# A change to a kernel

A Trainium2 kernel in raw Bass. Each change is traced through the code before it is run; then its result is given, and at the end why.

## The inputs

From the reference program:

~~~python
kernel_name = 'mk_hybrid_d1_jaxref_r8_484a71'
~~~

The reference program's inputs, by name, type and shape:

~~~text
L0_attn_a_x: float32 [4, 256, 512]
L0_attn_a_w_attn: float32 [1536, 512]
L0_attn_a_w_proj: float32 [512, 512]
L0_attn_a_adapter_wte: float32 [10, 512]
L0_attn_a_gating: float32 [1]
L0_attn_b_in_proj_w: float32 [18560, 512]
L0_attn_b_conv_w: float32 [10240, 1, 4]
L0_attn_b_conv_b: float32 [10240]
L0_attn_b_dt_bias: float32 [128]
L0_attn_b_A_log: float32 [128]
L0_attn_b_D: float32 [128]
L0_attn_b_norm_w: float32 [8192]
L0_attn_b_out_w: float32 [512, 8192]
L0_ffn_weight: float32 [512, 512]
L0_ffn_bias: float32 [512]
L0_ffn_centroids: float32 [64, 512]
L0_ffn_assignments: int32 [512]
~~~

## The kernel

This version passes the check below. Parts that the changes do not touch are left out, as marked.

~~~python
from contextlib import ExitStack
import numpy as np
import concourse.bass as bass
from concourse import mybir
F32 = mybir.dt.float32
F32R = mybir.dt.float32r
BF16 = mybir.dt.bfloat16
I32 = mybir.dt.int32
ALU = mybir.AluOpType
ACT = mybir.ActivationFunctionType
AX = mybir.AxisListType
P = 128
B, T, C = 4, 256, 512
ROWS = B * T
NT = ROWS // P
KT = C // P
EPS = 1e-5
MASKED = -1e30
HEADS, HD = 32, 16
# ... lines 20 to 23 left out
NCL = 64
# ... lines 25 to 27 left out
PAIRS = MH // 2 // MG
NXT = MH * MP // P
GHEADS = MH // MG
BLK = 3 * P
# ... lines 32 to 36 left out
def layernorm_stats(nc, dve, x, t, stats, mv, s, base):
    dve.bn_stats(stats[:, t, :], x[:, t, :]).then_inc(s["stat"], 1)
    dve.wait_ge(s["stat"], 2 * (base + t) + 1)
    dve.bn_aggr(mv[:, t, :], stats[:, t, :]).then_inc(s["stat"], 1)
def layernorm_rstd(pool, t, mv, mhalf, s, base):
    pool.wait_ge(s["stat"], 2 * (base + t + 1))
    pool.tensor_scalar(mv[:, t, 1:2], mv[:, t, 1:2], EPS, None, ALU.add).then_inc(s["veps"], 1)
    pool.wait_ge(s["veps"], base + t + 1)
    pool.tensor_tensor(mv[:, t, 1:2], mv[:, t, 1:2], mhalf[:, 0:1], ALU.pow).then_inc(s["rstd"], 1)
    pool.wait_ge(s["rstd"], base + t + 1)
# ... lines 47 to 49 left out
def build_layernorm(nc, sh, ctx, tag, bank0, n=NT, into=None, banks=2, xn=None):
    ln = Shared()
    ln.n = n
    ln.stats = ctx.enter_context(nc.sbuf_tensor(tag + "_stats", [P, NT, 6], F32))
    ln.mv = ctx.enter_context(nc.sbuf_tensor(tag + "_mv", [P, NT, 2], F32))
    ln.xn = xn
    if xn is None:
        ln.xn = ctx.enter_context(nc.sbuf_tensor(tag + "_xn", [P, 2, C], F32))
    ln.hi, ln.lo = into or [ctx.enter_context(nc.sbuf_tensor(tag + name, [P, KT, n * P], F32R))
                            for name in ("_xnT_hi", "_xnT_lo")]
    ln.bank0 = bank0
    ln.s = {k: sh.sem(f"{tag}_{k}") for k in ("stat", "veps", "rstd", "shift", "xn", "turned", "hi", "lo")}
# ... lines 62 to 70 left out
    def turn_pe(pe, t):
        pe.wait_ge(ln.s["xn"], t + 1)
        at_least(pe, ln.s["lo"], t + 1 - banks)
        for k in range(KT):
            last = pe.transpose(sh.ps[:, ln.bank0 + t % banks, k * P:(k + 1) * P],
                                ln.xn[:, t % 2, k * P:(k + 1) * P], sh.ident[:, :])
        last.then_inc(ln.s["turned"], 1)
    def place(t):
        return slice((t % ln.n) * P, (t % ln.n + 1) * P)
    def psum(t):
        return sh.ps[:, ln.bank0 + t % banks, :].rearrange("p (k c) -> p k c", k=KT)
    def hi_act(act, t):
        act.wait_ge(ln.s["turned"], t + 1)
        act.copy(ln.hi[:, :, place(t)], psum(t)).then_inc(ln.s["hi"], 1)
    def lo_dve(dve, t):
        dve.wait_ge(ln.s["hi"], t + 1)
        dve.tensor_tensor(ln.lo[:, :, place(t)], psum(t), ln.hi[:, :, place(t)].bitcast(F32),
                          ALU.subtract).then_inc(ln.s["lo"], 1)
    ln.stats_dve, ln.rstd_pool, ln.normalize_act = stats_dve, rstd_pool, normalize_act
    ln.turn_pe, ln.hi_act, ln.lo_dve, ln.place = turn_pe, hi_act, lo_dve, place
    return ln
def three_pass(pe, out, lhs, rhs, tiles=KT, fresh=True):
    for k in range(tiles):
        (lh, ll), (rh, rl) = lhs(k), rhs(k)
        pe.matmul(out, lh, rh, start=(fresh and k == 0), stop=False)
        pe.matmul(out, lh, rl, start=False, stop=False)
        last = pe.matmul(out, ll, rh, start=False, stop=(k == tiles - 1))
    return last
def build_attention(nc, sh, ins):
    with ExitStack() as ctx:
        def sb(name, shape, dt=F32):
            return ctx.enter_context(nc.sbuf_tensor("att_" + name, shape, dt))
        sem = lambda name: sh.sem("att_" + name)
        ps, x = sh.ps, sh.x
# ... lines 105 to 117 left out
        def isb(name, shape, dt=F32):
            return inner.enter_context(nc.sbuf_tensor("att_" + name, shape, dt))
        with inner:
# ... lines 121 to 134 left out
            made, misc = sem("made"), sem("misc_in")
# ... lines 136 to 139 left out
            turned, turn_out = sem("turned"), sem("turn_out")
# ... lines 141 to 155 left out
            def _(sp):
                def load_x(t):
                    sp.dma_start(x[:, t, :], ins["x"][t * P:(t + 1) * P, :]).then_inc(sh.x_arrived[t], 16)
# ... lines 159 to 183 left out
            def _(pool):
# ... lines 185 to 193 left out
                pool.memset(sh.mhalf[:, :], -0.5).then_inc(made, 1)
                pool.memset(sh.ident[:, :], 0.0).then_inc(made, 1)
                pool.memset(sh.zeros[:, :], 0.0).then_inc(made, 1)
                pool.wait_ge(made, 3)
                pool.affine_select(out=sh.ident[:, :], in_=sh.ident[:, :], compare_op=ALU.not_equal, fill=1.0,
                                   base=0, pattern=[[-1, P]], channel_multiplier=1).then_inc(made, 1)
# ... lines 200 to 207 left out
                for t in range(NT):
# ... lines 209 to 212 left out
                    if t == 0:
                        lo_split(8)
                        lo_split(10)
                        pool.affine_select(out=sh.mask_qk[:, :], in_=sh.zeros[:, :], compare_op=ALU.is_ge,
                                           fill=MASKED, base=0, pattern=[[-1, P]], channel_multiplier=1)\
                            .then_inc(made, 1)
                        pool.wait_ge(made, 4)
                        pool.tensor_copy(sh.ident16[:, :], sh.ident[:, :]).then_inc(made, 1)
# ... lines 221 to 234 left out
            def _(act):
                act.dma_start(cos[:, :, :], ins["cos"]).then_inc(misc, 16)
                act.dma_start(sin[:, :, :], ins["sin"]).then_inc(misc, 16)
                act.dma_start(gate[:, :], ins["gating"].partition_broadcast(P)).then_inc(misc, 16)
                def split_hi(n):
                    c, k = chunks[n]
                    act.wait_ge(w_in[n % NRAW], 16 * (n // NRAW + 1))
                    act.copy(wq_hi[:, c, k, :], wq_raw[:, n % NRAW, :]).then_inc(w_hi_done, 1)
# ... lines 243 to 247 left out
                def turn_to(dst, t, which, half):
                    act.wait_ge(turned, 4 * t + 2 * which + half + 1)
# ... lines 250 to 258 left out
                act.dma_start(pre_raw[:, :, 0:NPRE], ins["prefix_T"]).then_inc(misc, 16)
# ... lines 260 to 364 left out
            def _(pe):
# ... lines 366 to 373 left out
                def project(t, c, first, end):
# ... lines 375 to 377 left out
                    if first == 0:
                        if t == 0:
                            wait_lo(pe, KT * (c + 1))
# ... lines 381 to 386 left out
                        if c == 0:
                            pe.wait_ge(ln.s["lo"], t + 1)
# ... lines 389 to 392 left out
                def turn(t, which, half):
# ... lines 394 to 399 left out
                    last.then_inc(turned, 1)
                def scores(u):
                    b, hg = units[u]
                    if u == 0:
                        pe.wait_ge(made, 6)
# ... lines 405 to 427 left out
                pe.wait_ge(made, 4)
                ln.turn_pe(pe, 0)
                for t in range(NT):
# ... lines 431 to 439 left out
                    if t + 1 < NT:
                        ln.turn_pe(pe, t + 1)
# ... lines 442 to 469 left out
                for g in range(HG):
                    last = pe.transpose(ps[:, 0, g * NPRE:(g + 1) * NPRE], ak_rows[:, 4 * g:4 * g + 4, :],
                                        sh.ident[0:NPRE, 0:NPRE])
                last.then_inc(ad_turned, 1)
        probs = sb("probs", [P, 3, 4, BLK])
        yT = sb("yT", [P, 2, HG, T])
        w_raw = sb("wp_raw", [P, 2, C])
        w_hi, w_lo = sb("wp_hi", [P, KT, C], F32R), sb("wp_lo", [P, KT, C], F32R)
# ... lines 478 to 484 left out
        y_hi, y_lo = sb("y_hi", [P, 2, KT, P], F32R), sb("y_lo", [P, 2, KT, P], F32R)
        wp_in = [sem(f"wp_in{k}") for k in range(KT)]
# ... lines 487 to 521 left out
        def _(sp):
            for k in range(KT):
                at_least(sp, wp_lo, k - 1)
                sp.dma_start(w_raw[:, k % 2, :], ins["w_proj_T"][k * P:(k + 1) * P, :]).then_inc(wp_in[k], 16)
        @block.gpsimd
        def _(pool):
# ... lines 528 to 533 left out
            for i in range(NI):
                pool.wait_ge(exped, i + 1)
                for cols in (slice(0, P), slice(T, BLK)):
                    diag = probs[:, i % 3, :, cols]
                    last = pool.affine_select(out=diag, in_=diag, compare_op=ALU.is_ge, fill=0.0, base=0,
                                              pattern=[[0, 4], [1, P]], channel_multiplier=-1)
                last.then_inc(causal, 1)
                if i < KT:
                    split_w(i)
        @block.scalar
        def _(act):
            for i in range(n_steps):
                if i < NI:
                    act.wait_ge(scored2, i + 1)
                    at_least(act, pv, i - 2)
                    act.activation(probs[:, i % 3, :, :], ps[:, 0:4, 0:BLK], ACT.Exp).then_inc(exped, 1)
# ... lines 550 to 555 left out
        def _(dve):
            def bank(n):
                return ps[:, 6 + n % 2, :]
            def run(stage, t):
                n = first_use[(stage, t)]
                dve.wait_ge(aux, n + uses[stage])
                if stage == "m_turn":
                    cols = qT[:, :, t * P:(t + 1) * P]
                    dve.tensor_tensor(cols, cols, bank(n)[:, 0:P].unsqueeze(1).broadcast_to([P, HG, P]),
                                      ALU.add).then_inc(aux_free, 1)
                elif stage == "a_scores":
# ... lines 567 to 572 left out
                elif stage == "a_turn":
# ... lines 574 to 581 left out
                elif stage == "a_values":
# ... lines 583 to 586 left out
                elif stage == "y_turn":
                    half_of = [bank(n + half).rearrange("p (h c) -> p h c", c=SLOT) for half in range(2)]
                    hs = [slice(16 * half, 16 * half + 16) for half in range(2)]
# ... lines 590 to 600 left out
                elif stage == "y_turn2":
                    src = bank(n).rearrange("p (k c) -> p k c", k=KT)
# ... lines 603 to 606 left out
                elif stage == "project":
# ... lines 608 to 610 left out
            for i in range(n_steps):
# ... lines 612 to 615 left out
                if 0 <= j < NI:
                    dve.wait_ge(pv, j + 1)
                    dve.tensor_copy(yT[:, (j // HG) % 2, j % HG, :], ps[:, 4 + j % 2, 0:T]).then_inc(pv_out, 1)
# ... lines 619 to 621 left out
        def _(pe):
            def scores(i):
# ... lines 624 to 627 left out
                for s in range(4):
                    out, r = ps[:, s, :], slice(32 * s, 32 * s + 32)
                    pe.matmul(out[:, 0:T], kT[r, hg, b * T:b * T + P], qT[r, hg, b * T:(b + 1) * T],
                              start=True, stop=False, skip_group_check=True)
                    last = pe.matmul(out[:, T:BLK], kT[r, hg, b * T + P:(b + 1) * T], qT[r, hg, b * T + P:(b + 1) * T],
                              start=False, stop=True, skip_group_check=True)
                last.then_inc(scored2, 1)
            def values(i):
# ... lines 636 to 638 left out
                for s in range(4):
                    out, h = ps[32 * s:32 * s + 32, 4 + i % 2, 0:T], 4 * hg + s
                    pe.matmul(out, v[:, 2 * b, h, :], probs[:, i % 3, s, 0:T], start=True, stop=False)
                    last = pe.matmul(out[:, P:T], v[:, 2 * b + 1, h, :], probs[:, i % 3, s, T:BLK],
                                     start=False, stop=True)
                last.then_inc(pv, 1)
            def run(stage, t):
                n = first_use[(stage, t)]
                b, tb = t // 2, slice((t % 2) * P, (t % 2 + 1) * P)
                if stage == "a_turn":
                    pe.wait_ge(a_exp, t + 1)
                elif stage == "a_values":
                    pe.wait_ge(aux_free, first_use[("a_turn", t)] + 1)
                elif stage == "y_turn":
                    pe.wait_ge(pv_out, HG * (b + 1))
                elif stage == "y_turn2":
                    pe.wait_ge(y_ready, t + 1)
                elif stage == "project":
                    pe.wait_ge(wp_lo, KT)
                    pe.wait_ge(aux_free, first_use[("y_turn2", t)] + 1)
                for part in range(uses[stage]):
                    at_least(pe, aux_free, n + part - 1)
                    out = ps[:, 6 + (n + part) % 2, :]
                    if stage == "m_turn":
                        last = pe.transpose(out[:, 0:P], qmax[:, t, :], sh.ident[:, :])
                    elif stage == "a_scores":
# ... lines 665 to 667 left out
                    elif stage == "a_turn":
                        for g in range(PG):
                            last = pe.transpose(out[0:8 * NPRE, g * P:(g + 1) * P], ea[:, t % 2, 8 * g:8 * g + 8, :],
                                                sh.ident[:, :])
                    elif stage == "a_values":
# ... lines 673 to 675 left out
                    elif stage == "y_turn":
                        for g in range(4):
                            last = pe.transpose(out[:, g * P:(g + 1) * P], yT[:, b % 2, 4 * part + g, tb],
                                                sh.ident[:, :])
                    elif stage == "y_turn2":
                        for k in range(KT):
                            last = pe.transpose(out[:, k * P:(k + 1) * P], y[:, t % 2, 8 * k:8 * k + 8, :],
                                                sh.ident[:, :])
                    elif stage == "project":
                        last = three_pass(pe, out, lambda k: (y_hi[:, t % 2, k, :], y_lo[:, t % 2, k, :]),
# ... lines 686 to 698 left out
                    run(*job)
SOFT = 8
def ffn_parts(nc, sh, ctx, tag, m, ln, logit_banks, dense_banks):
    f = Shared()
# ... lines 703 to 709 stand in the diff
    LAST = 2 * SOFT + 2
    def half_of(h):
        return slice(4 * h, 4 * h + 4)
    def logits_of(h):
        return ps[:, logit_banks[h], 0:4 * NCL].rearrange("p (t c) -> p t c", c=NCL)
    def w_high(act, k):
        act.wait_ge(f.w_in, 16)
        act.copy(m.w_hi[:, k, :], m.w_raw[:, k, :]).then_inc(f.w_hi_done, 1)
    def w_low(engine, k):
# ... lines 719 to 733 stand in the diff
        three_pass(pe, bank, lambda k: (ln.hi[:, k, ln.place(t)], ln.lo[:, k, ln.place(t)]),
                   lambda k: (m.w_hi[:, k, :], m.w_lo[:, k, :]), fresh=False).then_inc(dense, 1)
    def turn_best(pe, h):
        pe.wait_ge(sm, SOFT * h + 6)
        pe.transpose(ps[0:NCL, ln.bank0, h * P:(h + 1) * P], m.best[:, h, :], sh.ident[:, :]).then_inc(best_T, 1)
    def spread_mask(pe):
        pe.wait_ge(sm, LAST)
        pe.matmul(ps[:, ln.bank0 + 1, :], m.chosen, sh.one_hot[:, :], start=True, stop=True).then_inc(mask_ps, 1)
    def exp_half(act, h):
        act.wait_ge(sm, SOFT * h + 2)
        act.activation(m.prob[:, half_of(h), :], m.prob[:, half_of(h), :], ACT.Exp, scale=1.0 / TEMPERATURE)\
           .then_inc(ex, 1)
    def wait_x(engine, t):
        engine.wait_ge(f.x_odd if t % 2 else f.x_even, t // 2 + 1)
    def add_part(engine, t):
        engine.wait_ge(dense_read, t + 1)
        engine.tensor_tensor(x[:, t, :], x[:, t, :], m.part[:, t % 4, :], ALU.add)\
# ... lines 751 to 757 stand in the diff
                          m.row[:, 0, rows].unsqueeze(2).broadcast_to([P, 4, NCL]), ALU.subtract).then_inc(sm, 1)
    def best_half(dve, h):
        rows, prob = half_of(h), m.prob[:, half_of(h), :]
        dve.wait_ge(ex, h + 1)
        dve.tensor_reduce(m.row[:, 1, rows], prob, AX.X, ALU.add).then_inc(sm, 1)
        dve.wait_ge(sm, SOFT * h + 3)
        dve.reciprocal(m.row[:, 2, rows], m.row[:, 1, rows]).then_inc(sm, 1)
        dve.wait_ge(sm, SOFT * h + 4)
        dve.tensor_tensor(prob, prob, m.row[:, 2, rows].unsqueeze(2).broadcast_to([P, 4, NCL]), ALU.mult)\
           .then_inc(sm, 1)
        dve.wait_ge(sm, SOFT * h + 5)
        dve.tensor_reduce(m.best[:, h, :], prob.rearrange("p t c -> p c t"), AX.X, ALU.max).then_inc(sm, 1)
        dve.tensor_reduce(m.row[:, 0, rows], prob, AX.X, ALU.max).then_inc(sm, 1)
        dve.wait_ge(sm, SOFT * h + 7)
        dve.tensor_scalar(m.row[:, 3, rows], m.row[:, 0, rows], THRESHOLD, None, ALU.is_gt).then_inc(sm, 1)
    def cluster_mask(dve):
        dve.wait_ge(best_T, 2)
        dve.tensor_reduce(m.best_c, ps[0:NCL, ln.bank0, 0:2 * P], AX.X, ALU.max).then_inc(sm, 1)
        dve.wait_ge(sm, LAST - 1)
        dve.tensor_scalar(m.chosen, sh.zeros[0:NCL, :], m.best_c[:, 0:1], THRESHOLD, ALU.add, ALU.is_gt)\
           .then_inc(sm, 1)
# ... lines 779 to 781 left out
    def take_dense(dve, t):
        dve.wait_ge(dense, t + 1)
        if t >= 4:
            wait_x(dve, t - 4)
        dve.scalar_tensor_tensor(out=m.part[:, t % 4, :], in0=ps[:, dense_banks[t % len(dense_banks)], :],
                                 scalar=m.row[:, 3, t:t + 1], in1=m.mask, op0=ALU.mult, op1=ALU.mult)\
           .then_inc(dense_read, 1)
    def rows_pool(pool):
# ... lines 790 to 814 stand in the diff
            ln.stats_dve(dve, t)
        for t in range(NT):
            if t + 3 < NT:
# ... lines 818 to 827 stand in the diff
        cluster_mask(dve)
        for t in range(NT):
            take_dense(dve, t)
            if t % 2:
                add_part(dve, t)
    def rows_act(act, between):
        ln.normalize_act(act, 0)
        for t in range(NT):
# ... lines 836 to 844 stand in the diff
    return f
def build_ffn(nc, sh, ins):
    with ExitStack() as ctx:
        def sb(name, shape, dt=F32):
            return ctx.enter_context(nc.sbuf_tensor("ffn1_" + name, shape, dt))
        sem = lambda name: sh.sem("ffn1_" + name)
        m = Shared()
        m.w_raw, m.w_hi, m.w_lo = sb("w_raw", [P, KT, C]), sb("w_hi", [P, KT, C], F32R), sb("w_lo", [P, KT, C], F32R)
        m.prob, m.row, m.best = sb("prob", [P, NT, NCL]), sb("row", [P, 4, NT]), sb("best", [P, 2, NCL])
        m.best_c, m.chosen = sb("best_c", [NCL, 1])[:, :], sb("chosen", [NCL, P], BF16)[:, :]
# ... lines 855 to 861 stand in the diff
        bias_in, bias_done = sem("bias_in"), sem("bias_done")
        ln = build_layernorm(nc, sh, ctx, "ffn1_ln", 6)
        f = ffn_parts(nc, sh, ctx, "ffn1", m, ln, (2, 1), (3, 4, 5, 0, 2))
# ... lines 865 to 876 stand in the diff
            pool.wait_ge(bias_done, 1)
            pool.tensor_copy(sh.two_ones[:, :], two_ones[:, :]).then_inc(bias_done, 1)
            for t in range(4):
                ln.rstd_pool(pool, t)
            pool.wait_ge(c_done, 1)
            pool.tensor_tensor(sh.c_lo[:, :, :], c_raw[:, :, :], sh.c_hi[:, :, :].bitcast(F32), ALU.subtract)\
# ... lines 883 to 890 left out
            pool.affine_select(out=bias[:, :], in_=bias_high[:, :].bitcast(F32), compare_op=ALU.is_ge, fill=0.0,
                               base=0, pattern=[[0, C]], channel_multiplier=-1).then_inc(bias_done, 1)
            ln.rstd_pool(pool, 5)
            pool.affine_select(out=bias_low[:, :], in_=bias_low[:, :], compare_op=ALU.is_ge, fill=0.0,
                               base=-1, pattern=[[0, C]], channel_multiplier=1).then_inc(bias_done, 1)
            pool.wait_ge(bias_done, 6)
            pool.tensor_tensor(sh.bias_parts[:, :], bias[:, :], bias_low[:, :], ALU.add).then_inc(bias_done, 1)
            ln.rstd_pool(pool, 6)
            f.w_low(pool, 0)
            ln.rstd_pool(pool, 7)
# ... lines 901 to 907 stand in the diff
                .then_inc(hot, 1)
            f.rows_pool(pool)
        @block.scalar
        def _(act):
            def between(t):
                if t == 0:
                    act.wait_ge(c_in, 16)
                    act.copy(sh.c_hi[:, :, :], c_raw[:, :, :]).then_inc(c_done, 1)
                if 2 <= t < 2 + KT:
                    f.w_high(act, t - 2)
            f.rows_act(act, between)
# ... lines 919 to 922 left out
        def _(pe):
            def before_mask():
                pe.wait_ge(hot, 2)
            def before_logits():
                pe.wait_ge(c_done, 2)
            def before_dense():
                pe.wait_ge(bias_done, 7)
            f.rows_pe(pe, (), before_logits, before_dense, before_mask)
# ... lines 931 to 949 left out
def build_mixer(nc, sh, ins, out):
    with ExitStack() as ctx:
        def sb(name, shape, dt=F32):
            return ctx.enter_context(nc.sbuf_tensor("mix_" + name, shape, dt))
        sem = lambda name: sh.sem("mix_" + name)
        ps, x = sh.ps, sh.x
        w_stream, wo_stream = ins["w_in_stream"], ins["w_out_T"]
        cum_rows = nc.dram_tensor("cum_rows", (MH, ROWS), F32, kind="Internal").ap()
        xnT_hi = sb("xnT_hi", [P, KT, ROWS], F32R)
        xnT_lo = sb("xnT_lo", [P, KT, ROWS], F32R)
# ... lines 960 to 964 left out
        w_raw = sb("w_raw", [P, RAW, KT * P])
        w_split = sb("w_split", [P, 2, 2, KT, P], F32R)
# ... lines 967 to 978 left out
        with ExitStack() as inner:
            def isb(name, shape, dt=F32):
                return inner.enter_context(nc.sbuf_tensor("mdt_" + name, shape, dt))
            ln = build_layernorm(nc, sh, inner, "mln", 6, into=(xnT_hi, xnT_lo))
            wd_raw, wd_hi, wd_lo = isb("dt_raw", [P, KT, P]), isb("dt_hi", [P, KT, P], F32R), isb("dt_lo", [P, KT, P], F32R)
            head = isb("head", [MH, 3])
            z, e, s1, w2, pl = (isb(n, [MH, ROWS]) for n in ("z", "e", "s1", "w2", "poly"))
            dt, da, cum, ones = (isb(n, [MH, ROWS]) for n in ("dt", "da", "cum", "ones"))
            made, w_in, c_in, w_done = sem("dt_made"), sem("dt_w_in"), sem("dt_c_in"), sem("dt_w_done")
            proj, step, ex, moved = sem("dt_proj"), sem("dt_step"), sem("dt_exp"), sem("dt_moved")
            turned = sem("dt_turned")
# ... lines 990 to 992 left out
            def _(sp):
                sp.dma_start(wd_raw[:, :, :].rearrange("p k c -> p (k c)"), w_stream[0, :, :]).then_inc(w_in, 16)
                sp.dma_start(head[:, 0:1], ins["dt_bias"].unsqueeze(1)).then_inc(c_in, 16)
                sp.dma_start(head[:, 1:2], ins["A_log"].unsqueeze(1)).then_inc(c_in, 16)
                sp.dma_start(consts[:, :, :], ins["consts"]).then_inc(c_in, 16)
                sp.dma_start(lead_w[:, :], ins["lead_w"]).then_inc(c_in, 16)
                sp.dma_start(norm_w[:, :, :], ins["norm_w"]).then_inc(c_in, 16)
                for n in range(1, RAW + 1):
                    sp.dma_start(w_raw[:, n % RAW, :], w_stream[n, :, :]).then_inc(w_arrived[n % RAW], 16)
                sp.wait_ge(c_in, 5 * 16)
# ... lines 1003 to 1006 left out
            def _(pool):
# ... lines 1008 to 1014 left out
                pool.memset(ones[:, :], 1.0).then_inc(made, 1)
# ... lines 1016 to 1018 left out
            def _(act):
                ln.normalize_act(act, 0)
                for t in range(NT):
# ... lines 1022 to 1024 left out
                    if t == 1:
                        act.wait_ge(w_in, 16)
                        act.copy(wd_hi[:, :, :], wd_raw[:, :, :]).then_inc(w_done, 1)
                act.wait_ge(c_in, 5 * 16)
                act.activation(head[:, 2:3], head[:, 1:2], ACT.Exp).then_inc(ex, 1)
                for half in range(2):
                    cols = slice(half * 512, (half + 1) * 512)
                    act.wait_ge(proj, half + 1)
                    act.activation(e[:, cols], ps[:, half, :], ACT.Abs, bias=head[:, 0:1]).then_inc(ex, 1)
                    act.activation(z[:, cols], ps[:, half, :], ACT.Relu, bias=head[:, 0:1]).then_inc(ex, 1)
                act.wait_ge(ex, 5)
                act.activation(e[:, :], e[:, :], ACT.Exp, scale=-1.0).then_inc(ex, 1)
            @block.vector
            def _(dve):
# ... lines 1039 to 1049 left out
                dve.wait_ge(ex, 6)
# ... lines 1051 to 1063 left out
                dve.wait_ge(made, 1)
                for b in range(B):
                    tb = slice(b * T, (b + 1) * T)
                    chained(dve.tensor_tensor_scan(cum[:, tb], ones[:, tb], da[:, tb], 0.0, ALU.mult, ALU.add))
                for n in range(4):
                    dve.wait_ge(turned, n + 1)
# ... lines 1070 to 1073 left out
            def _(pe):
                for t in range(NT):
                    ln.turn_pe(pe, t)
                pe.wait_ge(w_done, 2)
                for half in range(2):
                    pe.wait_ge(ln.s["lo"], 4 * half + 4)
                    cols = slice(half * 512, (half + 1) * 512)
                    three_pass(pe, ps[:, half, :], lambda k: (wd_hi[:, k, :], wd_lo[:, k, :]),
                               lambda k: (xnT_hi[:, k, cols], xnT_lo[:, k, cols])).then_inc(proj, 1)
                pe.wait_ge(ex, 5)
                for n in (1, 2):
                    pe.wait_ge(w_lo_done, n)
                    for half in range(2):
                        cols = slice(half * 512, (half + 1) * 512)
                        three_pass(pe, ps[:, 2 * n - 2 + half, :],
                                   lambda k: (w_hi[:, n % 2, k, :], w_lo[:, n % 2, k, :]),
                                   lambda k: (xnT_hi[:, k, cols], xnT_lo[:, k, cols])).then_inc(projected, 1)
                for n in range(4):
                    pe.wait_ge(step, STEPS)
                    src = (dt, cum)[n // 2]
                    for j in range(4):
                        t = 4 * (n % 2) + j
                        last = pe.transpose(ps[:, 4 + n, j * P:(j + 1) * P], src[:, t * P:(t + 1) * P],
                                            sh.ident[:, :])
                    last.then_inc(turned, 1)
# ... lines 1099 to 1103 left out
        bcT = sb("bcT", [P, 2, ROWS])
        bT, cT = bcT[:, 0, :], bcT[:, 1, :]
        spread = sb("spread", [P, 2, B, BLK])
        cb = sb("cb", [P, B, BLK])
        decay = sb("decay", [P, 2, B, BLK])
        xT = sb("xT", [P, 2, ROWS])
        x_dt = sb("x_dt", [P, NT, P])
        gated = sb("gated", [P, 2, ROWS])
        g_hi, g_lo = sb("g_hi", [P, 4, ROWS], F32R), sb("g_lo", [P, 4, ROWS], F32R)
        square = sb("square", [P, ROWS])
        squares = sb("squares", [P, ROWS])
# ... lines 1115 to 1120 left out
        spread_in = [sem(f"spread_in{a}") for a in range(2)]
# ... lines 1122 to 1131 left out
        m = Shared()
        m.w_raw = flat(bcT[:, :, :], "a t").rearrange("p (k c) -> p k c", c=C)
        m.w_hi = flat(g_hi[:, 0:2, :], "s t").rearrange("p (k c) -> p k c", c=C)
        m.w_lo = flat(w_split[:, :, :, :, :], "h s k c").rearrange("p (k c) -> p k c", c=C)
        m.prob = flat(cb[:, :, :], "b c")[:, 0:NT * NCL].rearrange("p (t c) -> p t c", c=NCL)
# ... lines 1137 to 1142 stand in the diff
        f = ffn_parts(nc, sh, ctx, "ffn2", m, ln, (2, 3), (4, 5, 6, 7, 2))
        block = ctx.enter_context(nc.Block())
        def n_product(g, item):
            return LEAD + len(NEXT) * g + NEXT.index(item)
        def n_conv(g, item):
            return LEAD - 2 + len(CONVS) * g + CONVS.index(item)
        def n_gate(g, k):
            return 1 + PAIRS * g + k - 1
        def bank_of(item):
            return 2 * (NEXT.index(item) % 2)
# ... lines 1153 to 1156 left out
        def n_aux(g, use):
            if isinstance(g, int) and g == 0:
                return LEAD_AUX + AUX_FIRST.index(use)
            return LEAD_AUX + len(AUX_FIRST) - len(AUX) + len(AUX) * g + AUX.index(use)
# ... lines 1161 to 1166 left out
        def aux_of(use):
            return aux_bank(AUX.index(use))
# ... lines 1169 to 1177 left out
        def _(sp):
# ... lines 1179 to 1182 left out
                at_least(sp, wo_lo_done, PAIRS * g + k - 1)
                sp.dma_start(wo_raw[:, k % 2, :], wo_stream[bass.ds(PAIRS * g + k, 1), :, :])\
                    .then_inc(wo_arrived[k % 2], 16)
            def load_spread(g, k, a):
                head = GHEADS * g + 2 * k + a
# ... lines 1188 to 1194 stand in the diff
                    load_spread(g, 0, 0)
                    load_spread(g, 0, 1)
                w = ahead(last)
                for k in range(PAIRS):
                    more = not (last and k == PAIRS - 1)
                    mine = w[2 * k:2 * k + 2]
                    if last and k == 4:
                        sp.wait_ge(aux, n_aux(g, ("cb", B - 1)) + 1)
                        sp.dma_start(m.w_raw, ins["w_ffn_T"].rearrange("(k p) n -> p k n", p=P)).then_inc(f.w_in, 16)
# ... lines 1204 to 1222 left out
        def _(pool):
            def split_w(n, at, uses):
# ... lines 1225 to 1228 left out
                one = ones1[:, 0:1].unsqueeze(2).broadcast_to([P, KT, P])
# ... lines 1230 to 1241 left out
            def gate_pair(g, k):
                pair = PAIRS * g + k
                for half in range(2):
                    cols = slice(half * 512, (half + 1) * 512)
                    pool.wait_ge(silu_g, 2 * pair + half + 1)
                    pool.wait_ge(y_skip, 2 * pair + half + 1)
                    pool.tensor_tensor(gated[:, k % 2, cols], xT[:, k % 2, cols], gated[:, k % 2, cols], ALU.mult)\
                        .then_inc(y_gated, 1)
                for half in range(2):
                    cols = slice(half * 512, (half + 1) * 512)
                    pool.wait_ge(g_hi_done, 2 * pair + half + 1)
                    pool.tensor_tensor(g_lo[:, k % 4, cols], gated[:, k % 2, cols],
                                       g_hi[:, k % 4, cols].bitcast(F32), ALU.subtract).then_inc(g_lo_done, 1)
# ... lines 1255 to 1257 left out
                    pool.tensor_tensor(squares[:, :], squares[:, :], square[:, :], ALU.add).then_inc(summed, 1)
            def group_rstd(g, at):
                pool.wait_ge(aux_free, at)
                pool.tensor_tensor(rstd[:, :], rstd[:, :], sh.mhalf[:, 0:1].broadcast_to([P, NT]), ALU.pow)\
# ... lines 1262 to 1276 stand in the diff
                    mine = w[2 * k:2 * k + 2]
                    for dg, j in mine[:1]:
                        split_ahead(g, dg, j)
                    if k:
                        add_square(g, k - 1)
                    elif not first:
                        add_square(g - 1, PAIRS - 1)
# ... lines 1284 to 1297 stand in the diff
                            f.w_low(pool, j)
                    gate_pair(g, k)
                    if more:
                        causal(g, k + 1, 1)
# ... lines 1302 to 1314 left out
        def _(act):
# ... lines 1316 to 1326 left out
            def cur_conv(item):
                c = CONVS.index(item)
                return cur[:, c * MK + MK - 1:c * MK + MK], cur[:, len(CONVS) * MK + c:len(CONVS) * MK + c + 1]
            def exps(g, k, a, batches):
# ... lines 1331 to 1334 left out
                for b in batches:
                    act.activation(decay[:, a, b, 0:T], spread[:, a, b, 0:T], ACT.Exp,
                                   bias=cur_ncum[:, 2 * b, hc:hc + 1])
                    last = act.activation(decay[:, a, b, T:BLK], spread[:, a, b, T:BLK], ACT.Exp,
# ... lines 1339 to 1350 left out
            def high(g, k, first):
                if not (first and k < 4):
                    act.wait_ge(aux, slots_free(g, k))
                for half in range(2):
                    cols = slice(half * 512, (half + 1) * 512)
                    act.wait_ge(y_gated, 2 * (PAIRS * g + k) + half + 1)
                    act.activation(g_hi[:, k % 4, cols], gated[:, k % 2, cols], ACT.Identity).then_inc(g_hi_done, 1)
# ... lines 1358 to 1368 left out
            def body(g, first, last):
                act.wait_ge(cur_ready, g + 1)
                for k in range(PAIRS):
                    has_next = not (last and k == PAIRS - 1)
                    buf = (k + 1) % 2
                    if has_next:
                        w, bias = cur_conv(("x", k + 1))
                        tap = lambda half: tap0(n_product(g, ("x", k + 1)), xT[:, buf, :], w, bias, half)
# ... lines 1377 to 1386 left out
                    elif not first:
# ... lines 1388 to 1390 left out
                    if has_next:
                        silu_conv(n_conv(g, ("x", k + 1)), xT[:, buf, :])
# ... lines 1393 to 1398 left out
                    if not has_next:
                        act.wait_ge(aux, n_aux(g, ("out", k, 3)) + 1)
                        for j in range(KT):
# ... lines 1402 to 1412 left out
            for n, dst in ((1, bT), (2, cT), (3, xT[:, 0, :])):
# ... lines 1414 to 1416 left out
            for n, dst in ((1, bT[:, :]), (2, cT[:, :]), (3, xT[:, 0, :])):
# ... lines 1418 to 1425 left out
        def _(dve):
            def conv_taps(n_cv, dst, w, half, bank=0):
                dve.wait_ge(tapped, 2 * n_cv + half + 1)
                d = dst[:, half * 512:(half + 1) * 512].rearrange("p (b t) -> p b t", t=T)
                src = ps[:, bank + half, :].rearrange("p (b t) -> p b t", t=T)
                for shift in range(1, MK):
                    done = 6 * n_cv + 3 * half + shift
                    if shift > 1:
                        dve.wait_ge(convolved, done - 1)
                    dve.scalar_tensor_tensor(out=d[:, :, shift:T], in0=src[:, :, 0:T - shift],
                                             scalar=w[:, MK - 1 - shift:MK - shift], in1=d[:, :, shift:T],
# ... lines 1437 to 1444 left out
            def cur_w(item):
                c = CONVS.index(item)
# ... lines 1447 to 1451 left out
            def take_cb(g, batches):
                for b in batches:
                    dve.wait_ge(aux, n_aux(g, ("cb", b)) + 1)
                    dve.tensor_copy(cb[:, b, :], aux_of(("cb", b))[:, 0:BLK]).then_inc(aux_free, 1)
# ... lines 1456 to 1482 left out
            def body(g, first, last):
# ... lines 1484 to 1491 left out
                for k in range(PAIRS):
# ... lines 1493 to 1502 left out
                    if has_next:
                        conv_taps(n_conv(g, ("x", k + 1)), xT[:, (k + 1) % 2, :], cur_w(("x", k + 1)), 0)
# ... lines 1505 to 1508 left out
                    if has_next:
                        conv_taps(n_conv(g, ("x", k + 1)), xT[:, (k + 1) % 2, :], cur_w(("x", k + 1)), 1)
# ... lines 1511 to 1518 left out
                    for half in range(2):
                        dve.wait_ge(y_done, 2 * pair + half + 1)
                        cols = slice(half * 512, (half + 1) * 512)
                        dve.scalar_tensor_tensor(out=xT[:, k % 2, cols], in0=xT[:, k % 2, cols],
# ... lines 1523 to 1530 left out
            for n, dst in ((1, bT), (2, cT), (3, xT[:, 0, :])):
# ... lines 1532 to 1551 left out
        def _(pe):
            readers = [("conv", 0), ("conv", 1)]
            def product(n, at, reader):
# ... lines 1555 to 1557 left out
                for half in range(2):
# ... lines 1559 to 1562 left out
                    cols = slice(half * 512, (half + 1) * 512)
                    three_pass(pe, ps[:, 2 * ((at + 1) % 2) + half, :],
                               lambda k: (w_hi[:, at % 2, k, :], w_lo[:, at % 2, k, :]),
                               lambda k: (xnT_hi[:, k, cols], xnT_lo[:, k, cols])).then_inc(projected, 1)
            def next_product(g, item):
                product(n_product(g, item), LEAD + NEXT.index(item),
                        ("gate", n_gate(g, item[1])) if item[0] == "g" else ("conv", n_conv(g, item)))
            def turn_x(uses, conv, buf):
                pe.wait_ge(silu_x, conv + 1)
                for half in range(2):
                    at_least(pe, aux_free, uses + half - 1)
                    for j in range(4):
                        t = 4 * half + j
                        last = pe.transpose(aux_bank(half)[:, j * P:(j + 1) * P], xT[:, buf, t * P:(t + 1) * P],
                                            sh.ident[:, :])
                    last.then_inc(aux, 1)
            def out_rows(uses, pairs, s0, t, wait):
# ... lines 1580 to 1583 left out
                cols = slice(t * P, (t + 1) * P)
                three_pass(pe, aux_bank(t), lambda s: (g_hi[:, s0 + s, cols], g_lo[:, s0 + s, cols]),
# ... lines 1586 to 1601 left out
            def y_of_pair(g, k, first):
# ... lines 1603 to 1606 left out
                for half in range(2):
                    for b in (2 * half, 2 * half + 1):
                        for a in range(2):
                            out = ps[64 * a:64 * a + 64, 4 + half, (b % 2) * T:(b % 2 + 1) * T]
                            m = decay[:, a, b, :]
                            pe.matmul(out, x_dt[:, 2 * b, 64 * a:64 * a + 64], m[:, 0:T], start=True, stop=False)
                            last = pe.matmul(out[:, P:T], x_dt[:, 2 * b + 1, 64 * a:64 * a + 64], m[:, T:BLK],
# ... lines 1614 to 1619 left out
            def b_dot_c(g):
                pe.wait_ge(silu_x, n_conv(g, CONVS[0]))
                for b in range(B):
                    at_least(pe, aux_free, n_aux(g, ("cb", b)) - 1)
                    out = aux_of(("cb", b))
                    t0 = b * T
                    pe.matmul(out[:, 0:T], bT[:, t0:t0 + P], cT[:, t0:t0 + T], start=True, stop=False,
                              skip_group_check=True)
                    pe.matmul(out[:, T:BLK], bT[:, t0 + P:t0 + T], cT[:, t0 + P:t0 + T], start=False, stop=True,
# ... lines 1629 to 1661 left out
            turn_x(0, 2, 0)
            over_groups(pe, body)
            for t in range(NT):
                if t == 4:
                    sum_squares(MG - 1, TAIL + 4)
# ... lines 1667 to 1673 stand in the diff
        sh.enter = ctx.enter_context
        sh.held = []
        def sem(name):
            sh.held.append(nc.alloc_semaphore(name=name))
            return sh.held[-1]
        sh.sem = sem
        sb = lambda name, shape, dt=F32: ctx.enter_context(nc.sbuf_tensor(name, shape, dt))
        sh.ps = ctx.enter_context(nc.psum_tensor("ps", [P, 8, 512], F32))
        sh.x = sb("x", [P, NT, C])
        sh.ident, sh.ident16 = sb("ident", [P, P]), sb("ident16", [P, P], BF16)
        sh.zeros = sb("zeros", [P, P], BF16)
        sh.mask_qk = sb("mask_qk", [P, P], BF16)
        sh.mhalf = sb("minus_half", [P, 1])
        sh.x_arrived = [sh.sem(f"x_arrived{t}") for t in range(NT)]
        def end_of_phase():
            nc.clear_and_free_semaphores(sh.held)
            sh.held = []
# ... lines 1691 to 1697 stand in the diff
        end_of_phase()
        build_mixer(nc, sh, ins, out)
        end_of_phase()
def rope_tables():
    theta = (1.0 / np.float32(10000.0) ** (np.arange(0, HD, 2, dtype=np.float32) / np.float32(HD))).astype(np.float32)
    angle = np.outer(np.arange(T, dtype=np.float32), theta).astype(np.float32)
    angle = np.concatenate([angle, angle], axis=-1)
    place = lambda a: np.ascontiguousarray(a.astype(np.float32).reshape(2, P, HD).transpose(1, 0, 2))
    return place(np.cos(angle)), place(np.sin(angle))
def mixer_arrays(a):
    tiles = a["L0_attn_b_in_proj_w"].reshape(-1, P, KT, P).transpose(0, 3, 2, 1)
# ... lines 1709 to 1716 left out
    for g in range(MG):
# ... lines 1718 to 1720 left out
        consts[g, :, len(CONVS) * (MK + 1):] = skip[g].T
    return {
        "w_in_stream": tiles[order].reshape(len(order), P, KT * P),
        "w_out_T": a["L0_attn_b_out_w"].T.reshape(NXT, P, C),
# ... lines 1725 to 1730 left out
def kernel(**inputs):
# ... lines 1732 to 1735 left out
    arrays = {
        "x": a["L0_attn_a_x"].reshape(ROWS, C),
        "w_attn_T": a["L0_attn_a_w_attn"].T,
        "w_proj_T": a["L0_attn_a_w_proj"].T,
        "prefix_T": a["L0_attn_a_adapter_wte"].T.reshape(KT, P, NPRE).transpose(1, 0, 2),
        "gating": a["L0_attn_a_gating"],
        "cos": cos, "sin": sin,
        "w_ffn_T": a["L0_ffn_weight"].T,
        "centroids_T": a["L0_ffn_centroids"].T.reshape(KT, P, NCL).transpose(1, 0, 2),
# ... lines 1745 to 1749 left out
    ins, given = {}, {}
    for name, v in arrays.items():
        v = np.ascontiguousarray(v)
        given["in_" + name] = v
        ins[name] = nc.dram_tensor("in_" + name, v.shape, mybir.dt.from_np(v.dtype), kind="ExternalInput").ap()
    out = nc.dram_tensor("out_rows", (ROWS, C), F32, kind="ExternalOutput").ap()
    build(nc, ins, out)
    r = run_bass_kernel_spmd(nc, [given], core_ids=[0])
    return r.results[0]["out_rows"].reshape(B, T, C)
~~~

## The check

Each version is built for the chip and then run in the instruction-level simulator with its race detector on. The run must end, and the outputs must be finite and agree with the reference within bounds. A version can fail by a data race, a semaphore race, a deadlock, NaN or inf, wrong values, a read of memory that it has not written, or a refusal by the build. The simulator fills memory that was never written with NaN and refuses most reads of bytes that still belong to an earlier tile.

## Change 1, to the kernel above

~~~diff
--- before.py
+++ after.py
@@ -703,7 +703,8 @@
     ps, x = sh.ps, sh.x
     sem = lambda name: sh.sem(f"{tag}_{name}")
     f.w_in, f.w_hi_done, f.w_lo_done = sem("w_in"), sem("w_hi_done"), sem("w_lo_done")
-    logits, sm, ex, best_T = sem("logits"), sem("softmax"), sem("exp"), sem("best_T")
+    logits, logits_out, turned = sem("logits"), sem("logits_out"), sem("logits_turned")
+    sm, ex, best_T = sem("softmax"), sem("exp"), sem("best_T")
     mask_ps, masked = sem("mask_ps"), sem("masked")
     dense, dense_read = sem("dense"), sem("dense_read")
     f.x_even, f.x_odd = sem("x_even"), sem("x_odd")
@@ -719,15 +720,26 @@
         engine.wait_ge(f.w_hi_done, k + 1)
         engine.tensor_tensor(m.w_lo[:, k, :], m.w_raw[:, k, :], m.w_hi[:, k, :].bitcast(F32), ALU.subtract)\
               .then_inc(f.w_lo_done, 1)
-    def row_logits(pe, t):
-        pe.wait_ge(ln.s["lo"], t + 1)
-        three_pass(pe, ps[:, logit_banks[t // 4], (t % 4) * NCL:(t % 4 + 1) * NCL],
-                   lambda k: (ln.hi[:, k, ln.place(t)], ln.lo[:, k, ln.place(t)]),
-                   lambda k: (sh.c_hi[:, k, :], sh.c_lo[:, k, :])).then_inc(logits, 1)
+    def half_logits(pe, h):
+        pe.wait_ge(ln.s["lo"], 4 * h + 4)
+        cols = slice(h * 512, (h + 1) * 512)
+        three_pass(pe, ps[:, logit_banks[h], :], lambda k: (sh.c_hi[:, k, :], sh.c_lo[:, k, :]),
+                   lambda k: (ln.hi[:, k, cols], ln.lo[:, k, cols])).then_inc(logits, 1)
+    def copy_logits(act, h):
+        act.wait_ge(logits, h + 1)
+        act.copy(m.logits_T[:, h * 512:(h + 1) * 512], ps[0:NCL, logit_banks[h], :]).then_inc(logits_out, 1)
+    def turn_logits(pe, h):
+        pe.wait_ge(logits_out, h + 1)
+        for j in range(4):
+            t = 4 * h + j
+            last = pe.transpose(ps[:, logit_banks[h], j * NCL:(j + 1) * NCL], m.logits_T[:, t * P:(t + 1) * P],
+                                sh.ident[0:NCL, 0:NCL])
+        last.then_inc(turned, 1)
     def dense_rows(pe, t, before_dense):
         if t == 0:
             pe.wait_ge(f.w_lo_done, KT)
             before_dense()
+        pe.wait_ge(ln.s["lo"], t + 1)
         at_least(pe, dense_read, t - len(dense_banks) + 1)
         bank = ps[:, dense_banks[t % len(dense_banks)], :]
         pe.matmul(bank, sh.two_ones[:, :], sh.bias_parts[:, :], start=True, stop=False)
@@ -751,7 +763,7 @@
               .then_inc(f.x_odd if t % 2 else f.x_even, 1)
     def centre_half(dve, h):
         rows = half_of(h)
-        dve.wait_ge(logits, 4 * h + 4)
+        dve.wait_ge(turned, h + 1)
         dve.tensor_reduce(m.row[:, 0, rows], logits_of(h), AX.X, ALU.max).then_inc(sm, 1)
         dve.wait_ge(sm, SOFT * h + 1)
         dve.tensor_tensor(m.prob[:, rows, :], logits_of(h),
@@ -790,25 +802,34 @@
         for t in range(0, NT, 2):
             add_part(pool, t)
     def rows_pe(pe, early, before_logits, before_dense, before_mask):
+        def dense(t):
+            if t < NT:
+                dense_rows(pe, t, before_dense)
+        done = 0
         ln.turn_pe(pe, 0)
-        for t in range(NT):
-            if t + 1 < NT:
-                ln.turn_pe(pe, t + 1)
-            if t == 0:
+        for t in range(1, NT):
+            ln.turn_pe(pe, t)
+            if t == 5:
                 before_logits()
-            row_logits(pe, t)
-            if t in early:
-                dense_rows(pe, early.index(t), before_dense)
-            if t == NT - 1:
-                turn_best(pe, 0)
-        n = len(early)
-        for t in range(n, NT):
-            dense_rows(pe, t, before_dense)
-            if t == n + 1:
-                turn_best(pe, 1)
-            if t == n + 2 - (n > 2):
-                before_mask()
-                spread_mask(pe)
+                half_logits(pe, 0)
+            elif t in early:
+                dense(done)
+                done += 1
+            if t == 6:
+                turn_logits(pe, 0)
+        half_logits(pe, 1)
+        dense(done)
+        turn_logits(pe, 1)
+        turn_best(pe, 0)
+        dense(done + 1)
+        dense(done + 2)
+        turn_best(pe, 1)
+        if done < 2:
+            dense(done + 3)
+        before_mask()
+        spread_mask(pe)
+        for t in range(done + 3 + (done < 2), NT):
+            dense(t)
     def rows_dve(dve, row_of_x, before_mask):
         for t in range(3):
             row_of_x(t)
@@ -818,10 +839,8 @@
                 row_of_x(t + 3)
                 ln.stats_dve(dve, t + 3)
             ln.lo_dve(dve, t)
-            if t == 5:
-                centre_half(dve, 0)
-            if t == 6:
-                best_half(dve, 0)
+        centre_half(dve, 0)
+        best_half(dve, 0)
         centre_half(dve, 1)
         best_half(dve, 1)
         before_mask()
@@ -836,9 +855,11 @@
             if t + 1 < NT:
                 ln.normalize_act(act, t + 1)
             ln.hi_act(act, t)
+            between(t)
             if t == 6:
-                exp_half(act, 0)
-            between(t)
+                copy_logits(act, 0)
+        exp_half(act, 0)
+        copy_logits(act, 1)
         exp_half(act, 1)
     f.w_high, f.w_low, f.wait_x = w_high, w_low, wait_x
     f.rows_pool, f.rows_pe, f.rows_dve, f.rows_act = rows_pool, rows_pe, rows_dve, rows_act
@@ -855,7 +876,8 @@
         m.mask, m.part = sb("mask", [P, C])[:, :], sb("part", [P, 4, C])
         bias, bias_low = sb("bias", [2, C]), sb("bias_low", [2, C])
         bias_high, two_ones = sb("bias_high", [2, C], F32R), sb("two_ones", [2, P])
-        c_raw = sb("c_raw", [P, KT, NCL])
+        c_raw = sb("c_raw", [P, KT, P])
+        m.logits_T = sb("logits_T", [NCL, ROWS])
         assigned, assigned_f = sb("assigned", [NCL, C], I32), sb("assigned_f", [NCL, C])
         cluster_id = sb("cluster_id", [NCL, 1])
         c_in, misc, made, c_done, hot = sem("c_in"), sem("misc_in"), sem("made"), sem("c_done"), sem("hot")
@@ -865,12 +887,14 @@
         block = ctx.enter_context(nc.Block())
         @block.sync
         def _(sp):
-            sp.dma_start(c_raw[:, :, :], ins["centroids_T"]).then_inc(c_in, 16)
+            sp.wait_ge(made, 1)
+            sp.dma_start(c_raw[:, :, 0:NCL], ins["centroids_T"]).then_inc(c_in, 16)
             sp.dma_start(bias[:, :], ins["ffn_bias"].partition_broadcast(2)).then_inc(bias_in, 16)
             sp.dma_start(m.w_raw[:, :, :], ins["w_ffn_T"].rearrange("(k p) n -> p k n", p=P)).then_inc(f.w_in, 16)
             sp.dma_start(assigned[:, :], ins["assignments"].partition_broadcast(NCL)).then_inc(misc, 16)
         @block.gpsimd
         def _(pool):
+            pool.memset(c_raw[:, :, :], 0.0).then_inc(made, 1)
             pool.iota(cluster_id[:, :], pattern=[[0, 1]], base=0, channel_multiplier=1,
                       allow_small_or_imprecise_dtypes=True).then_inc(made, 1)
             pool.memset(two_ones[:, :], 1.0).then_inc(bias_done, 1)
@@ -901,7 +925,7 @@
             for k in range(1, KT):
                 f.w_low(pool, k)
             pool.wait_ge(misc, 16)
-            pool.wait_ge(made, 1)
+            pool.wait_ge(made, 2)
             pool.tensor_copy(assigned_f[:, :], assigned[:, :]).then_inc(hot, 1)
             pool.wait_ge(hot, 1)
             pool.tensor_scalar(sh.one_hot[:, :], assigned_f[:, :], cluster_id[:, 0:1], None, ALU.is_equal)\
@@ -1137,6 +1161,7 @@
         m.row, m.best = sb("ffn_row", [P, 4, NT]), sb("ffn_best", [P, 2, NCL])
         m.best_c, m.chosen = sb("ffn_best_c", [NCL, 1])[:, :], sb("ffn_chosen", [NCL, P], BF16)[:, :]
         m.mask = xT[:, 0, 0:C]
+        m.logits_T = xT[0:NCL, 1, :]
         m.part = flat(gated[:, :, :], "s t").rearrange("p (s c) -> p s c", c=C)
         ln = build_layernorm(nc, sh, ctx, "ffn2_ln", 0, into=(xnT_hi, xnT_lo),
                              xn=square[:, :].rearrange("p (s c) -> p s c", c=C))
@@ -1188,7 +1213,6 @@
                 at_least(sp, exped, head - 1)
                 row = cum_rows[bass.ds(head, 1), :].broadcast_to([P, ROWS]).rearrange("p (b t) -> p b t", t=T)
                 sp.dma_start(spread[:, a, :, 0:T], row).then_inc(spread_in[a], 16)
-                sp.dma_start(spread[:, a, :, T:BLK], row[:, :, P:T]).then_inc(spread_in[a], 16)
             def body(g, first, last):
                 if first:
                     load_wo(g, 0)
@@ -1262,15 +1286,15 @@
                     .then_inc(rstd_done, 1)
             def causal(g, k, a):
                 for b in range(B):
-                    diag = spread[:, a, b, :].rearrange("p (i c) -> p i c", c=P)[:, 0::2, :]
-                    last = pool.affine_select(out=diag, in_=diag, compare_op=ALU.is_ge, fill=MASKED, base=0,
-                                              pattern=[[0, 2], [1, P]], channel_multiplier=-1)
+                    blocks = spread[:, a, b, :].rearrange("p (i c) -> p i c", c=P)
+                    last = pool.affine_select(out=blocks[:, 0::2, :], in_=blocks[:, 0:2, :], compare_op=ALU.is_ge,
+                                              fill=MASKED, base=0, pattern=[[0, 2], [1, P]], channel_multiplier=-1)
                 last.then_inc(selected, 1)
             def body(g, first, last):
                 w = ahead(last)
                 if first:
                     for a in range(2):
-                        pool.wait_ge(spread_in[a], 32)
+                        pool.wait_ge(spread_in[a], 16)
                         causal(g, 0, a)
                 for k in range(PAIRS):
                     more = not (last and k == PAIRS - 1)
@@ -1284,14 +1308,14 @@
                     if k == 1 and not first:
                         group_rstd(g - 1, n_aux(g, ("var", 1)) + 1)
                     if more:
-                        pool.wait_ge(spread_in[0], 32 * (PAIRS * g + k + 2))
+                        pool.wait_ge(spread_in[0], 16 * (PAIRS * g + k + 2))
                     wo_low(g, k)
                     if more:
                         causal(g, k + 1, 0)
                     for dg, j in mine[1:]:
                         split_ahead(g, dg, j)
                     if more:
-                        pool.wait_ge(spread_in[1], 32 * (PAIRS * g + k + 2))
+                        pool.wait_ge(spread_in[1], 16 * (PAIRS * g + k + 2))
                     else:
                         pool.wait_ge(projected, 2 * (N_PRODUCTS - 1))
                         for j in range(KT):
@@ -1667,7 +1691,7 @@
                 out_rows(TAIL + t + 2 * (t // 4), PAIRS * MG, 2, t, t % 4 == 0)
             pe.wait_ge(silu_g, 2 * PAIRS * MG)
             pe.wait_ge(y_skip, 2 * PAIRS * MG)
-            f.rows_pe(pe, (2, 4, 6), lambda: None, lambda: None, lambda: None)
+            f.rows_pe(pe, (2, 4), lambda: None, lambda: None, lambda: None)
 def build(nc, ins, out):
     with ExitStack() as ctx:
         sh = Shared()
@@ -1691,7 +1715,7 @@
             nc.all_engine_barrier()
         build_attention(nc, sh, ins)
         end_of_phase()
-        sh.c_hi, sh.c_lo = sb("c_hi", [P, KT, NCL], F32R), sb("c_lo", [P, KT, NCL], F32R)
+        sh.c_hi, sh.c_lo = sb("c_hi", [P, KT, P], F32R), sb("c_lo", [P, KT, P], F32R)
         sh.one_hot = sb("one_hot", [NCL, C], BF16)
         sh.bias_parts, sh.two_ones = sb("bias_parts", [2, C], F32R), sb("two_ones", [2, P], F32R)
         build_ffn(nc, sh, ins)
~~~

### Trace

1. The hunks, in order.
   - Semaphores: `logits_out` and `turned` are added in `ffn_parts`.
   - `row_logits` becomes `half_logits`, `copy_logits` and `turn_logits`. These touch `logit_banks`, `m.logits_T` and `sh.c_hi/c_lo` (now the stationary side). `dense_rows` gains a wait on `lo`.
   - `centre_half` waits on `turned` instead of `logits`.
   - `rows_pe` is reordered, with a local `dense(t)`.
   - `rows_dve` moves half 0 after its loop. `rows_act` moves `between`, `exp_half` and the copies.
   - ffn1: `c_raw` is 128 wide, there is a new `logits_T`, a memset of `c_raw` increments `made`, SP waits `made` 1, and Pool waits `made` 2.
   - Mixer: `m.logits_T = xT[0:NCL, 1, :]`; the second spread DMA is gone; `causal` reads blocks 0,1 and writes 0,2; `spread_in` steps are 16; early is `(2, 4)`.
   - `c_hi` and `c_lo` widen to `[P, KT, P]`.

2. Shapes of the logits. Each stationary slice `sh.c_hi[:, k, :]` is [128,128] and each moving slice `ln.hi[:, k, cols]` is [128,512]. The output is 512 fp32, one 2 KiB bank, as the dt projection already does. Rows 64..127 come from the padding columns. Are those written? `pool.memset(c_raw[:, :, :], 0.0)` covers all 128 columns, the ACT copy gives 0 in `c_hi`, and the subtract gives 0 in `c_lo`. The product is `c @ xn.T`, so [centroid, row]. The ACT copy takes `ps[0:NCL, ...]`. Transposing a [64,128] slice with a 64x64 identity gives [128,64] at `j*64`; four of them fill columns 0..255, exactly what `logits_of(h)` reads. Tile t=4h+j lands in c-group j, so values match the old layout.

3. `c_raw` ordering. The DMA into columns 0..63 could land before the memset; `sp.wait_ge(made, 1)` forbids it. Both `made` increments are from Pool, memset first and iota second. The Trainium skill's GPSIMD page warns that cores run ahead of each other between Pool instructions, yet an instruction completes only once all eight have finished. Can iota complete first and meet SP's wait? Each core finishes its memset share before starting iota, so iota's full completion implies the memset's. The `made` 2 wait still covers `cluster_id`. ACT waits `c_in` 16, which follows the memset through SP. SP's wait cannot cycle, as the memset is Pool's first instruction.

4. PE order in ffn1, early `()`. turn 0..5, `before_logits` (c_done 2), `half_logits(0)` waiting lo 4, turn 6, `turn_logits(0)`, turn 7, `half_logits(1)` waiting lo 8, dense 0, `turn_logits(1)`, `turn_best(0)`, dense 1, 2, `turn_best(1)`, dense 3, mask, then `range(4, 8)`. All eight tiles appear once, in order. In ffn2, done=2: dense 0 at t=2, 1 at t=4, then 2, 3, 4, mask, `range(5, 8)`; again all eight.
   The local `dense` shadows the semaphore only inside `rows_pe`; `dense_rows` and `take_dense` still close over the semaphore.

5. Is there a wait cycle?
   - PE's `turn_logits(0)` needs logits_out 1. ACT reaches `copy_logits(0)` at t=6 after `hi_act(6)`, which needs turned 7. PE issued turn 6 before that transpose, and `half_logits(0)` earlier still. `normalize_act(7)` needs the slot of tile 5, turned before. Pool's statistics do not depend on logits.
   - After its loop ACT runs `exp_half(0)`, needing sm 2 from `centre_half(0)`, which needs `turned` 1. DVE reaches that after lo 7, needing hi 7 and PE turn 7. PE passes `turn_logits(0)` without sm, so all move.
   - ACT `copy_logits(1)` needs logits 2, issued by PE before `turn_logits(1)`. DVE's `best_half(0)` needs ex 1, already given. `centre_half(1)` needs turned 2, then ex 2 after sm 10, then `turn_best(1)` sm 14. `cluster_mask` gets best_T 2 and brings sm to 18 = LAST.
   - The first `dense_read` wait is for 1, at dense 5. In both layers this comes after `spread_mask`, so DVE can reach `take_dense(0)`. No cycle.

6. PSUM banks.
   - ffn1 dense 4 uses bank 2, the half 0 logits. `centre_half(0)` read it before sm 2, and PE has waited sm 14.
   - ffn2 is tighter: dense 4 on bank 2 comes before `turn_best(1)`, and `at_least(dense_read, 0)` gives nothing. But `turn_best(0)` stands earlier on PE with `pe.wait_ge(sm, SOFT * h + 6)`, sm 6, past both reads at sm 1 and 2. Closed.
   - `turn_logits` overwrites the bank ACT was reading; `logits_out` h+1 guards it. While DVE reads half 0, PE uses the other half's bank or a dense tile's (bank 3 in ffn1, bank 6 in ffn2), and ACT waits in `exp_half(0)`.
   - `turn_best` reuses bank0 and `spread_mask` bank0+1; lo 8 was waited in `half_logits(1)`, so tiles 6 and 7 are read out.
   - ffn2 dense 0 and 1 use banks 4 and 5 as before, behind `silu_g` and `y_skip`; dense 2 on bank 6 comes later than it did.

7. Removed waits. `row_logits` gave lo t+1 ahead of early dense; the new `pe.wait_ge(ln.s["lo"], t + 1)` restores it. `before_logits` stands at t=5, ahead of the first use of `c_hi/c_lo`. `w_lo_done` is still waited at dense 0.

8. `m.logits_T` in ffn2 is `xT[0:64, 1, 0:1024]`, 4 KiB per partition. Its last readers are the skip and gate products. ACT waited `y_gated` in `high` for the last pair, and Pool's gate follows `y_skip`. The earlier transposes of xT precede `x_dt` and y. `m.mask` uses slot 0 only. A writer in slot 1 in the tail would have to be in unprinted lines; none printed is.

9. Spread. Formerly columns T:BLK were `row[P:T]`, which is block 1, then masked. Now `out=blocks[:, 0::2, :]` takes `in_=blocks[:, 0:2, :]`: block 0 to 0, block 1 to 2, and block 1 stays unmasked. Overlap is block 0 onto itself, element for element; block 2 is not read. The [[0,2],[1,128]] pattern applies the same diagonal to both. Pool now writes T:BLK after an earlier head's ACT reads of it: SP's `at_least(sp, exped, head - 1)` precedes the DMA whose `spread_in` Pool waits, so it is ordered.
   Counts per slot: first 16; pair 1 at g=0, k=0 is 32; the last, with pair index N-1, is 16N. One DMA per slot is in flight, since the next waits for `exped`, which follows the mask. ACT's wait in `exps` is in lines left out, and so cannot be quoted.

10. Space. ffn1 grows by 1 KiB, 4 KiB and 2 KiB; the mixer by 2 KiB. Printed mixer and shared buffers come to about 170 KiB, with `wo_raw` and the output splits unprinted. The total cannot be formed, but 2 KiB is small. Four new semaphores over two phases, cleared between, are also small.

11. DVE `m.row`: half 0 finishes before half 1 starts, on disjoint `rows`; each `sm` wait is unchanged.

12. Weighing. No printed line leads to a fault. The riskiest access is ffn2's dense 4 into bank 2, closed by the sm 6 wait of `turn_best(0)`; next is the out-of-place `causal`, closed by `exped` through `spread_in`. What remains is the unprinted space total and the hidden ACT wait. The forecast is that it will pass.

Verdict before the run: it passes the check (chance of passing: 86 in 100).

### Result

The version passed the check. It also gave the right result on a Trainium2 chip.

## Why change 1 passed

A near version failed with a data race:

~~~text
PsumBankConflict: PSUM bank conflict (core 0): PE WRITE(ps) and the earlier DVE READ(ps) both use PSUM bank 2, partitions 0-31, and nothing orders them: the earlier instruction is DVE instruction #1694 and engine PE is only synchronized with DVE instructions through #1693.
Prior Instruction I-9262 : DVE TensorReduce wait:S[ffn2_logits_turned]>=1 out=[dt.float32@mix_ffn_row_set:[[32, 128], [1, 4]]] in=[dt.float32@ps_set+1024:[[4096, 128], [64, 4], [1, 64]]] op=AluOpType.max axis=AxisListType.X  update:S[ffn2_softmax]++1
[cut]
~~~

From that version to this one:

~~~diff
--- before.py
+++ after.py
@@ -1692,5 +1692,5 @@
             pe.wait_ge(silu_g, 2 * PAIRS * MG)
             pe.wait_ge(y_skip, 2 * PAIRS * MG)
-            f.rows_pe(pe, (1, 2, 3, 6), lambda: None, lambda: None, lambda: None)
+            f.rows_pe(pe, (2, 4), lambda: None, lambda: None, lambda: None)
 def build(nc, ins, out):
     with ExitStack() as ctx:
~~~

The place that could most easily have broken is PSUM bank 2 in ffn2. `f = ffn_parts(nc, sh, ctx, "ffn2", m, ln, (2, 3), (4, 5, 6, 7, 2))` gives bank 2 to the half 0 logits and also to dense tile 4. That tile waits for nothing there: `at_least(pe, dense_read, t - len(dense_banks) + 1)` asks for 0.

With `(2, 4)`, `done` is 2 after the loop. The `dense(done)` ahead of `turn_best(pe, 0)` is tile 2, in bank 6. Tile 4 is `dense(done + 2)`, after `pe.wait_ge(sm, SOFT * h + 6)`. That sm 6 lies past both DVE reads of `logits_of(0)`, which post sm 1 and 2.

With `(1, 2, 3, 6)`, `done` is 4, so `dense(done)` is tile 4. Its bank 2 write follows only `turn_logits(pe, 0)` and `half_logits(pe, 1)`. The named DVE read waits `ffn2_logits_turned` >= 1 and increments `ffn2_softmax`, so it is `centre_half(dve, 0)`'s reduce. PE was synchronized only through DVE #1693, one short of it; that this came from the `lo` wait is likely. The PE instruction is not printed; the tile 4 bias matmul is likely.

The rule comes from the message and the PSUM skill page: two engines on one bank and quadrant must be ordered.

The trace in hindsight. The forecast was right. Step 6 decided it: it put ffn2's dense 4 on bank 2, saw that `dense_read` gives nothing there, and closed it with sm 6 of `turn_best(0)`, the order the near version lost. Step 4's tile order for `done` 2 supports it. Step 8 (writers of `xT` slot 1), step 9 (the ACT wait in `exps`) and step 10 (the space total) rested on left-out lines. The pass settles these for the checker, and the chip run gave the right result.

To carry over. When a list of early tiles or a loop order changes, recompute which tile index each later call gets and which PSUM bank it maps to. Then name the wait, earlier on PE, that orders the write after the other engine's last read of that bank.
